# A change to a kernel

A Trainium2 kernel in raw Bass. Each change is traced through the code before it is run; then its result is given, and at the end why.

## The inputs

From the reference program:

~~~python
kernel_name = 'mk_adj_resnorm_d2_adj_256_1ca573'
~~~

The reference program's inputs, by name, type and shape:

~~~text
x: float32 [8, 2048, 256]
adj: float32 [8, 2048, 2048]
L0_gnn_weight: float32 [256, 256]
L0_gnn_bias: float32 [256]
L1_gnn_epsilon: float32 []
L1_gnn_W1: float32 [256, 1024]
L1_gnn_b1: float32 [1024]
L1_gnn_rms_weight: float32 [1024]
L1_gnn_W2: float32 [1024, 256]
L1_gnn_b2: float32 [256]
~~~

## The kernel

This version passes the check below. Parts that the changes do not touch are left out, as marked.

~~~python
from contextlib import ExitStack
import concourse.bass as bass
from concourse import mybir
F32 = mybir.dt.float32
F32R = mybir.dt.float32r
ALU = mybir.AluOpType
ACT = mybir.ActivationFunctionType
P = 128
QUADS = 4
QP = P // QUADS
LN_EPS = 1e-5
DEG_EPS = 1e-5
# ... lines 13 to 15 left out
def build(nc, x, adj, w0, bias0, eps, w1, b1, rms_w, w2, b2, y):
    B, N, D = x.shape
    H = w1.shape[1]
    NT = N // P
    CH = 512
    NJ = N // CH
    TPC = CH // P
    DK = D // P
    HK = H // P
    QW = N // QUADS
    UT = 2
    UPC = NT // UT
    UNITS = 2 * NJ * UPC
    RING = 3
    assert D == 256 and QW == CH and UPC == 8 and TPC == QUADS and DK == 2
    adj_rows = adj.rearrange("b (Q k a) (q f) -> b k q a Q f", Q=QUADS, a=QP, q=QUADS)
    adj_nodes = adj.rearrange("b (q t c) m -> b t q c m", q=QUADS, c=QP)
# ... lines 33 to 39 stand in the diff
            return both.enter_context(nc.sbuf_tensor(name, shape, dt))
        def keep_sem(name):
            return both.enter_context(nc.semaphore(name))
        ident = keep("ident", [P, P])
        at_offset = nc.sbuf_base
        at = keep("at", [P, NT, N])
        def in_at(name, shape, block, dt=F32):
            return nc.alloc_sbuf_tensor_at(name, shape, dt, offset=at_offset + block * N * 4)
# ... lines 48 to 53 stand in the diff
        sum_rows = keep("sum_rows", [P, N])
        agg_offset = nc.sbuf_base
        agg = keep("agg", [P, 2, DK, CH], F32R)
        agg_rows = nc.alloc_sbuf_tensor_at("agg_rows", [P, QUADS, CH], F32, offset=agg_offset)
        b1_sb = keep("b1_sb", [P, HK])
        rms_sb = keep("rms_sb", [P, HK])
        agg_stored = keep_sem("agg_stored")
        agg_here = [keep_sem(f"agg_here{s}") for s in range(2)]
        w_ready = keep_sem("w_ready")
        psum = [both.enter_context(nc.psum_tensor(f"bank{i}", [P, CH], F32)) for i in range(8)]
        shared = locals()
        aggregate(nc, shared)
        dense(nc, shared)
SHIFTS = (9, 25)
POOL_UNITS = ((1, 4, 7), (1, 3), (3,), (2, 5), (1, 3, 7), (2, 6), (2, 6), (1, 3, 6))
DVE_SUMS = (13,)
# ... lines 70 to 78 left out
           (6, 3): [8], (6, 5): [9], (6, 6): [10], (7, 0): [11], (7, 1): [12], (7, 2): [13], (7, 3): [15], (7, 7): [14]}
X_PAIR_AT = {(7, p): [p] for p in range(8)}
X_FEAT_AT = {(7, 5): [0], (7, 6): [1], (7, 7): [2], (8, 0): [3], (8, 1): [4], (8, 2): [5], (8, 3): [6], (8, 4): [7]}
X1_FEAT_AT = {(3, 4): [0], (3, 5): [1], (3, 6): [2], (3, 7): [3], (4, 2): [4], (4, 3): [5], (4, 7): [6, 7]}
def aggregate(nc, g):
    B, N, D, NT, CH, NJ, TPC, DK, UT, UPC, UNITS, RING = (
# ... lines 85 to 92 stand in the diff
    CPB = 2 * NJ
    LU = NJ * UPC
    XS = 4
    X1S = 2 * TPC
    PAIRS = NT // UT
    assert (UNITS + len(SHIFTS)) % RING == 0
    with ExitStack() as ctx:
        def sb(name, shape, dt=F32):
            return ctx.enter_context(nc.sbuf_tensor(name, shape, dt))
        def sem(name):
            return ctx.enter_context(nc.semaphore(name))
        feat_offset = nc.sbuf_base
        feat = sb("feat", [P, NT, 2, D], F32R)
        unit_hi = sb("unit_hi", [P, RING, UT * CH], F32R)
        unit_lo = sb("unit_lo", [P, RING, UT * CH], F32R)
        w0s = sb("w0s", [P, DK, 2, D], F32R)
        fold = sb("fold", [P, P])
        bias = sb("bias", [P, D])
        eps_sb = sb("eps_sb", [P, 1])
        third = sb("third", [P, QUADS, CH])
        x_in = third[:, 0:2, :].rearrange("p q (s d) -> p (q s) d", d=D)
        y_lo = third[:, 2, :].rearrange("p (s d) -> p s d", d=D)
        part = sb("part", [P, NT, QUADS])
        sums = sb("sums", [P, NT])
        deg = sb("deg", [P, NT])
        dinv = sb("dinv", [P, NT])
        minus_half = sb("minus_half", [P, NT])
        wait_here = sb("wait_here", [P, 1])
        ln_eps = sb("ln_eps", [P, TPC])
        stats = sb("stats", [P, 6])
        mean_var = sb("mean_var", [P, TPC, 2])
        var_eps = sb("var_eps", [P, TPC])
        rstd = sb("rstd", [P, TPC])
        w0_in = sum_rows[:, 0:DK * D].rearrange("p (k d) -> p k d", d=D)
        w1_in = x1[:, :, :].rearrange("p (k i) n -> p k (i n)", k=DK)
        w2_in = sum_rows[:, :].rearrange("p (h d) -> p h d", d=D)
        agg_ps = [[psum[2 * s + ob] for ob in range(DK)] for s in range(2)]
        y_ps = psum[4:8]
        fold_ps = psum[7]
        feat_rows = [nc.alloc_sbuf_tensor_at(f"feat_rows{i}", [P, QUADS, CH], F32,
                                             offset=feat_offset + i * QUADS * CH * 4)[:, :, :] for i in range(4)]
        feat_x = nc.alloc_sbuf_tensor_at("feat_x", [P, NT, 2, D], F32, offset=feat_offset)
        places = [third[:, :, :], x1_rows[:, :, :], agg_rows[:, :, :], *feat_rows,
                  sum_rows[:, :].rearrange("p (q f) -> p q f", q=QUADS)]
        THIRD, X1_PLACE, AGG_PLACE, FEAT_PLACE, SUM_PLACE = 0, 1, 2, 3, 7
        FIRST_PLACES = [3, 4, 5, 6, 0, 1, 2, 3, 4, 5, 6, 0, 1, 2, 0, 1]
# ... lines 139 to 162 left out
        agg_hi = sem("agg_hi")
        agg_lo = sem("agg_lo")
# ... lines 165 to 179 left out
        def over_batches(eng, body):
            with eng.Fori(0, last_batch) as b:
# ... lines 182 to 187 left out
        def at_unit(c, u):
            j = c % NJ
            return at[:, UT * u:UT * u + UT, j * CH:(j + 1) * CH]
# ... lines 191 to 197 left out
        def wait_lo(eng, b, n):
            p = pool_units(n)
            if n - p:
                eng.wait_ge(dve_lo, b * (UNITS - POOL_TOTAL) + n - p)
            if p:
                eng.wait_ge(pool_lo, b * POOL_TOTAL + p)
# ... lines 204 to 255 left out
        def _(sp):
            sp.dma_start(w0_in, g["w0"].rearrange("(k p) d -> p k d", p=P)).then_inc(consts_in, 16)
            sp.dma_start(bias[:, :], g["bias0"].to_broadcast([P, D])).then_inc(consts_in, 16)
            sp.dma_start(eps_sb[:, :], g["eps"].to_broadcast([P, 1])).then_inc(consts_in, 16)
            with nc.allow_non_contiguous_dma(reason="a hidden unit's bias and weight go to its partition"):
                sp.dma_start(b1_sb[:, :], g["b1"].rearrange("(h p) -> p h", p=P)).then_inc(consts_in, 16)
                sp.dma_start(rms_sb[:, :], g["rms_w"].rearrange("(h p) -> p h", p=P)).then_inc(consts_in, 16)
            def wait_all(*waits):
                values = [v if isinstance(v, int) else sp.to_reg(v) for _, v in waits]
                for (semaphore, _), value in zip(waits, values):
                    sp.wait_ge(semaphore, value)
            def load_rows(b, k, first, *waits):
                rows = [adj_rows[b, k, q] for q in range(QUADS)]
                wait_all(*waits)
                for q in range(QUADS):
                    sp.dma_start(rows_view(k, first)[QP * q:QP * (q + 1), :, :], rows[q])\
# ... lines 272 to 278 left out
            def load_later(b, k):
# ... lines 280 to 283 left out
                elif before is not None:
                    load_rows(b + 1, k, False, (transposed, (b + 1) * NT + before + 1))
                elif s == THIRD:
                    load_rows(b + 1, k, False, (summed, (b + 1) * NT + 1))
                elif s == SUM_PLACE:
# ... lines 289 to 292 left out
            def load_x_pair(b, p, *waits):
                src = [x_pairs[b, q][:, UT * p:UT * (p + 1), :] for q in range(QUADS)]
                wait_all(*waits)
                for q in range(QUADS):
                    dst = feat_x[QP * q:QP * (q + 1), UT * p:UT * (p + 1), 1, :]
                    sp.dma_start(dst, src[q]).then_inc(x_pair_in[p], 16)
            def load_x(b, t):
                src = [x_rows[b, t, q] for q in range(QUADS)]
# ... lines 301 to 304 left out
                for q in range(QUADS):
                    sp.dma_start(x_in[QP * q:QP * (q + 1), t % XS, :], src[q]).then_inc(x_loaded[t % XS], 16)
            def store_x1(b, j):
                dst = x1_scratch[b * NJ + j]
                src = x1[:, TPC * (j % 2):TPC * (j % 2 + 1), :].rearrange("p t d -> p (t d)")
                sp.wait_ge(x1_ready, b * NT + TPC * (j + 1))
                sp.dma_start(dst, src).then_inc(x1_stored[j % 2], 16)
            for k in range(NT):
                load_first(k)
                if k + 1 == FEATS_FREE:
                    for p in range(PAIRS):
                        s = FEAT_PLACE + p // 2
                        used = max(n for n in range(NT) if FIRST_PLACES[n] == s)
                        load_x_pair(0, p, (act_summed, used + 1), (transposed, used + 1))
            def body(b, is_last):
                if not is_last:
                    sp.to_reg(b * (N * D) * 4)
                for c in range(1, CPB + 1):
                    for u in range(UPC):
# ... lines 324 to 333 left out
                        for p in X_PAIR_AT.get((c, u), []):
                            load_x_pair(b + 1, p, (unit_free, b * UNITS + (CPB - 1) * UPC + p + 1 + RING))
# ... lines 336 to 338 left out
                    load_for_dense()
            def load_for_dense():
                sp.wait_ge(x1_stored[0], B * (NJ // 2) * 16)
                sp.wait_ge(x1_stored[1], B * (NJ // 2) * 16)
                sp.wait_ge(feat_lo, B * 2 * NT)
                sp.wait_ge(transposed, B * NT)
                sp.dma_start(w1_in, g["w1"].rearrange("(k p) h -> p k h", p=P)).then_inc(w_in, 16)
                sp.dma_start(w2_in, g["w2"].rearrange("(h p) d -> p h d", p=P)).then_inc(w_in, 16)
# ... lines 347 to 353 stand in the diff
                sp.wait_ge(stored, B * NJ // 2 * 16)
        @block.scalar
        def _(act):
            def sum_first(k):
                if k in DVE_SUMS:
                    return
# ... lines 360 to 363 left out
                for q in range(QUADS):
                    last = act.activation(y_ps[q][:, :], rows_view(k, True)[:, q, :], ACT.Copy,
                                          accum_out=part[:, k, q:q + 1])
                last.then_inc(act_summed, 1)
            def sum_part(b, k):
                act.wait_ge(*rows_here(b + 1, k, False))
                act.wait_ge(act_summed, ACT_TILES + b * PART_TILES + k)
                for q in range(QUADS):
                    last = act.activation(y_ps[q][:, :], rows_view(k, False)[:, q, :], ACT.Copy,
                                          accum_out=part[:, k, q:q + 1])
                last.then_inc(act_summed, 1)
            def load_nodes(b, t):
# ... lines 376 to 381 left out
                for q in range(QUADS):
                    act.dma_start(sum_rows[QP * q:QP * (q + 1), :], rows[q]).then_inc(sum_rows_in, 16)
            def sum_nodes(b, t):
                act.wait_ge(sum_rows_in, (b * NODE_TILES + t - PART_TILES + 1) * 16 * QUADS)
                act.activation(sum_rows[:, :], sum_rows[:, :], ACT.Copy, accum_out=sums[:, t:t + 1])\
# ... lines 387 to 393 left out
            def split_x1(b, t):
                act.wait_ge(unit_free, b * UNITS + LU - UPC + t // UT + 1 + RING)
                act.wait_ge(x1_ready, b * NT + t + 1)
                act.copy(feat[:, t, 0, :], x1[:, t % X1S, :]).then_inc(feat_hi, 1)
            def split_unit(b, c, u):
                if c < NJ and u == 0:
                    act.wait_ge(transposed, b * NT + TPC * (c + 1))
                if c >= NJ and u == 0:
                    act.wait_ge(eps_added, b * NT + TPC * (c - NJ + 1))
                act.wait_ge(unit_free, b * UNITS + RING + units_before(c * UPC + u))
                act.copy(ring_view(unit_hi, c, u), at_unit(c, u)).then_inc(hi_ready, 1)
            def split_agg(b, c):
                act.wait_ge(unit_free, b * UNITS + UPC * (c + 1) + RING)
                if c == 0:
                    act.wait_ge(transposed, NT)
# ... lines 409 to 423 stand in the diff
                act.wait_ge(y_ready, b * NT + t + 1)
                act.wait_ge(y_used, b * NT + t + 1)
                act.activation(y_lo[:, t % 2, :], y_ps[t % TPC][:, D:2 * D], ACT.Copy,
                               scale=dinv[:, t:t + 1]).then_inc(ylo_ready, 1)
            act.sem_inc(agg_stored, 16)
            act.wait_ge(consts_in, 5 * 16)
            act.copy(w0s[:, :, 0, :], w0_in).then_inc(w0_hi, 1)
            for k in range(NT):
                sum_first(k)
            for p in range(3):
                for t in range(UT * p, UT * (p + 1)):
                    split_x(0, t)
            def unit(b, c, u):
                for p in X_FEAT_AT.get((c, u), []) if c == CPB else []:
                    for t in range(UT * p, UT * (p + 1)):
                        split_x(b, t)
                split_unit(b, c % CPB, u)
            for u in range(UPC):
                unit(0, CPB, u)
            def body(b, is_last):
                for c in range(1, CPB):
                    for u in range(UPC):
                        if u == 2:
                            split_agg(b, c - 1)
# ... lines 448 to 465 left out
                        elif c == CPB - 1 and u == 2:
                            act.wait_ge(w_in, 2 * 16)
                            wait_lo(act, b, LU + (NJ - 1) * UPC + 2)
                            act.copy(w1s[:, 0, :, :], w1_in).then_inc(w_hi, 1)
                            act.copy(w2s[:, :, 0, :], w2_in).then_inc(w_hi, 1)
                if is_last:
                    split_agg(b, CPB - 1)
                    store_agg(b, CPB - 1)
                    return
                for u in range(UPC):
                    if u == 2:
                        split_agg(b, CPB - 1)
                    if u == 3:
                        store_agg(b, CPB - 1)
                    unit(b + 1, CPB, u)
            over_batches(act, body)
        @block.gpsimd
        def _(pool):
# ... lines 484 to 486 left out
            pool.memset(ident[:, :], 0.0).then_inc(pool_consts, 1)
            pool.wait_ge(pool_consts, 2)
            pool.affine_select(out=ident[:, :], in_=ident[:, :], compare_op=ALU.not_equal, fill=1.0, base=0,
# ... lines 490 to 496 left out
            def split_unit(b, c, u):
                pool.wait_ge(hi_ready, b * UNITS + c * UPC + u + 1)
                pool.tensor_tensor(ring_view(unit_lo, c, u), at_unit(c, u),
                                   ring_view(unit_hi, c, u).bitcast(F32), ALU.subtract).then_inc(pool_lo, 1)
# ... lines 501 to 515 left out
            def body(b, is_last):
                for c in range(1, CPB):
# ... lines 518 to 531 left out
        def _(dve):
            dve.sem_inc(summed, 1)
            dve.sem_inc(y_used, 2)
            dve.sem_inc(agg_lo, 2)
            def transpose_rows(b, k, first):
                dve.wait_ge(*rows_here(b, k, first))
                src = rows_view(k, first).rearrange("p q (t c) -> p q t c", c=QP)
                dst = at[:, :, k * P:(k + 1) * P].rearrange("p t (q a) -> p q t a", a=QP)
                dve.transpose(dst, src).then_inc(transposed, 1)
# ... lines 541 to 546 left out
            def split_x(b, t):
                dve.wait_ge(feat_hi, b * 2 * NT + t + 1)
                dve.scalar_tensor_tensor(feat[:, t, 1, :], feat_x[:, t, 1, :], dinv[:, t:t + 1],
                                         feat[:, t, 0, :].bitcast(F32), op0=ALU.mult, op1=ALU.subtract)\
                    .then_inc(feat_lo, 1)
            def split_x1(b, t):
                dve.wait_ge(feat_hi, b * 2 * NT + NT + t + 1)
                dve.tensor_tensor(feat[:, t, 1, :], x1[:, t % X1S, :], feat[:, t, 0, :].bitcast(F32), ALU.subtract)\
                    .then_inc(feat_lo, 1)
            def split_unit(b, c, u):
# ... lines 557 to 559 left out
                dve.tensor_tensor(ring_view(unit_lo, c, u), at_unit(c, u),
                                  ring_view(unit_hi, c, u).bitcast(F32), ALU.subtract).then_inc(dve_lo, 1)
            def find_deg(b, tiles):
                dve.wait_ge(sums_folded, b + 1)
                folded = fold_ps[:, 0:tiles * QUADS].rearrange("p (t q) -> p t q", q=QUADS)
                for q in range(QUADS):
                    rows = slice(q * QP, (q + 1) * QP)
                    last = dve.tensor_scalar(deg[rows, 0:tiles], folded[rows, :, q], DEG_EPS, None, op0=ALU.add)
                if tiles < NT:
                    dve.wait_ge(node_summed, b * NODE_TILES)
# ... lines 570 to 576 stand in the diff
                last.then_inc(agg_lo, 1)
            dve.wait_ge(w0_hi, 1)
            dve.tensor_tensor(w0s[:, :, 1, :], w0_in, w0s[:, :, 0, :].bitcast(F32), ALU.subtract)\
                .then_inc(w0_ready, 1)
            for k in range(NT):
                sum_first(k)
# ... lines 583 to 587 left out
            def unit(b, c, u):
# ... lines 589 to 591 left out
                split_unit(b, c % CPB, u)
            for u in range(UPC):
                unit(0, CPB, u)
            def body(b, is_last):
                def add_up(t):
# ... lines 597 to 603 left out
                    x1_t = x1[:, t % X1S, :]
# ... lines 605 to 614 left out
                    last = dve.bn_aggr(mean_var[:, t % TPC, :], stats[:, :])
                    if t % TPC == TPC - 1:
                        last.then_inc(var_ready, 1)
                def normalise(j):
                    dve.wait_ge(rstd_ready, b * NJ + j + 1)
                    for i in range(TPC):
                        t = TPC * j + i
                        dve.tensor_scalar(x1[:, t % X1S, :], x1[:, t % X1S, :], mean_var[:, i, 0:1], rstd[:, i:i + 1],
                                          op0=ALU.subtract, op1=ALU.mult).then_inc(x1_ready, 1)
                def add_eps(j):
                    wait_lo(dve, b, UPC * (j + 1))
                    for t in range(TPC * j, TPC * (j + 1)):
                        diag = at[:, t, t * P:(t + 1) * P]
                        dve.scalar_tensor_tensor(diag, ident[:, :], eps_sb[:, 0:1], diag, op0=ALU.mult,
# ... lines 629 to 633 left out
                for c in range(1, CPB):
                    for u in range(UPC):
                        if c <= NJ and u == 3:
                            add_eps(c - 1)
                        if u == 2:
                            split_agg(b, c - 1)
# ... lines 640 to 655 left out
                        elif c == CPB - 1 and u == 4:
                            dve.wait_ge(w_hi, 1)
                            dve.tensor_tensor(w1s[:, 1, :, :], w1_in, w1s[:, 0, :, :].bitcast(F32), ALU.subtract)\
                                .then_inc(w_ready, 1)
                            dve.wait_ge(w_hi, 2)
                            dve.tensor_tensor(w2s[:, :, 1, :], w2_in, w2s[:, :, 0, :].bitcast(F32), ALU.subtract)\
                                .then_inc(w_ready, 1)
                if is_last:
                    split_agg(b, CPB - 1)
                    return
                for u in range(UPC):
                    if u == 2:
                        split_agg(b, CPB - 1)
                    unit(b + 1, CPB, u)
                    for k in T_AT.get((CPB, u), []):
# ... lines 671 to 673 left out
        def _(pe):
            pe.sem_inc(unit_free, RING)
# ... lines 676 to 683 left out
            def body(b, is_last):
                def times_w(j):
                    pe.wait_ge(agg_lo, b * CPB + j + 3)
# ... lines 687 to 689 left out
                    for i in range(TPC):
                        cols = slice(i * P, (i + 1) * P)
                        for k in range(DK):
                            pe.matmul(y_ps[i][:, :], agg[:, 0, k, cols], w0s[:, k, :, :].rearrange("p h d -> p (h d)"),
                                      start=(k == 0), stop=False)
                            last = pe.matmul(y_ps[i][:, 0:D], agg[:, 1, k, cols], w0s[:, k, 0, :],
                                             start=False, stop=(k == DK - 1))
                        last.then_inc(y_ready, 1)
                for c in range(CPB):
                    for u in range(UPC):
# ... lines 700 to 704 left out
                        if u == 0:
                            pe.wait_ge(agg_lo, b * CPB + c + 1)
# ... lines 707 to 714 left out
                        for tt in range(UT):
                            t = UT * u + tt
                            for ob in range(DK):
                                out = agg_ps[c % 2][ob][:, :]
                                f_hi = feat[:, t, 0, ob * P:(ob + 1) * P]
                                f_lo = feat[:, t, 1, ob * P:(ob + 1) * P]
                                pe.matmul(out, f_hi, hi[:, tt, :], start=(t == 0), stop=False)
                                pe.matmul(out, f_hi, lo[:, tt, :], start=False, stop=False)
                                last = pe.matmul(out, f_lo, hi[:, tt, :], start=False, stop=(t == NT - 1))
                        last.then_inc(unit_free, 1)
            over_batches(pe, body)
# ... lines 726 to 733 stand in the diff
        def sb(name, shape, dt=F32):
            return ctx.enter_context(nc.sbuf_tensor(name, shape, dt))
        def sem(name):
            return ctx.enter_context(nc.semaphore(name))
        b2_sb = sb("b2_sb", [P, D])
        ones = sb("ones", [P, P])
        minus_half4 = sb("minus_half4", [P, TPC])
        wait_here2 = sb("wait_here2", [P, 1])
        ln_eps4 = sb("ln_eps4", [P, TPC])
        x1_in = sb("x1_in", [P, 2, TPC, D])
# ... lines 744 to 750 stand in the diff
        out = sb("out", [P, 2, TPC, D])
        bstats = sb("bstats", [P, TPC, 6])
        mv = sb("mv", [P, TPC, 2])
        vare = sb("vare", [P, TPC])
        rstd2 = sb("rstd2", [P, TPC])
        h_ps = psum[0:2]
        o_ps = psum[2:6]
        sq_ps = psum[6]
        r_ps = psum[7]
        last_ps = [*h_ps, sq_ps, r_ps]
        b2_in = sem("b2_in")
# ... lines 762 to 767 stand in the diff
        sq_summed = sem("sq_summed")
        mean_ready = sem("mean_ready")
        rms_ready = sem("rms_ready")
        r_spread = sem("r_spread")
        z_ready = sem("z_ready")
        act_ready = sem("act_ready")
# ... lines 774 to 783 left out
        out_ready = sem("out_ready")
        out_stored = [sem(f"out_stored{s}") for s in range(2)]
        block = ctx.enter_context(nc.Block())
        def wait(eng, semaphore, value):
            if not isinstance(value, int) or value > 0:
                eng.wait_ge(semaphore, value)
# ... lines 790 to 802 stand in the diff
            return last_ps if isinstance(m, int) and NJ * m + o == NC - 1 else o_ps
        def there(m, o, back):
            if isinstance(m, int):
                return 0 <= NJ * m + o - back < NC
            return True
        def used(m, o):
            return m * (NJ // 2) + o // 2
        @block.sync
        def _(sp):
# ... lines 812 to 826 stand in the diff
                                 x1_scratch[NJ * m + o - 2]).then_inc(x1_here[o % 2], 16)
                if there(m, o, 3):
                    b, j = (m, o - 3) if o >= 3 else (m - 1, o - 3 + NJ)
                    wait(sp, out_ready, (NJ * m + o - 3) * TPC + TPC)
                    for q in range(QUADS):
                        sp.dma_start(y_rows[b, q][:, TPC * j:TPC * (j + 1), :],
                                     out[QP * q:QP * (q + 1), (o - 3) % 2, :, :])\
                            .then_inc(out_stored[(o - 3) % 2], 16)
            over_steps(sp, step)
            for s in range(2):
# ... lines 837 to 842 stand in the diff
                act.wait_ge(z_ready, n + 1)
                act.activation(cur, cur, ACT.Silu, scale=rms_sb[:, h:h + 1]).then_inc(act_ready, 1)
# ... lines 845 to 850 stand in the diff
                    return
                act.wait_ge(h_ready, i * HK + h + 1)
                if h == 0:
                    wait(act, sq_summed, i - 1)
                    if isinstance(m, int) and i == FILL:
                        act.wait_ge(squared, FILL * HK)
                else:
                    wait(act, sq_added, (i - 1) * (HK - 1) + h)
                dst = sq[:, h, :] if h else sum_sq[:, o % 2, :]
# ... lines 860 to 865 stand in the diff
                        wait(act, slo_ready, (i - 2) * HK + h + 1)
                        act.activation(hid[:, o % 2, h, :], h_ps[h % 2][:, :], ACT.Identity,
                                       bias=b1_sb[:, h:h + 1]).then_inc(h_ready, 1)
                        if h:
                            square(m, o, h - 1)
                    square(m, o, HK - 1)
                if there(m, o, 1):
                    for h in range(HK):
                        activate(m, o - 1, h)
            over_steps(act, step)
        @block.gpsimd
        def _(pool):
# ... lines 878 to 882 left out
            def add_square(m, o, h):
                i = NJ * m + o
                pool.wait_ge(squared, i * HK + h + 1)
                wait(pool, sq_added, i * (HK - 1) + h - 1)
                pool.tensor_tensor(sum_sq[:, o % 2, :], sum_sq[:, o % 2, :], sq[:, h, :], ALU.add)\
                    .then_inc(sq_added, 1)
            def step(m, o):
                i = NJ * m + o
                if there(m, o, 1):
                    pool.wait_ge(mean_ready, i)
                    pool.tensor_tensor(rms_inv[:, :], mean_sq[:, :], minus_half4[:, :], ALU.pow).then_inc(rms_ready, 1)
                if there(m, o, 0):
                    for h in (1, 2):
                        add_square(m, o, h)
                if there(m, o, 3):
                    pool.wait_ge(o_var, i - 2)
                    pool.tensor_tensor(vare[:, :], mv[:, :, 1], ln_eps4[:, :], ALU.add).then_inc(vare_ready, 1)
                    pool.wait_ge(vare_ready, i - 2)
                    pool.tensor_tensor(rstd2[:, :], vare[:, :], minus_half4[:, :], ALU.pow).then_inc(rstd2_ready, 1)
                if there(m, o, 0):
                    for h in range(3, HK):
                        add_square(m, o, h)
                if there(m, o, 2):
                    p = o % 2
                    pool.wait_ge(x1_here[p], (used(m, o - 2) + 1) * 16)
                    for t in range(TPC):
                        pool.tensor_tensor(x1_in[:, p, t, :], x1_in[:, p, t, :], b2_sb[:, :], ALU.add)\
                            .then_inc(x1_biased, 1)
            over_steps(pool, step)
        @block.vector
        def _(dve):
# ... lines 914 to 918 left out
            def square(m, o, blocks):
                i = NJ * m + o
                if isinstance(m, int) and i < FILL:
                    for h in blocks:
                        dve.wait_ge(h_ready, i * HK + h + 1)
                        cur = hid[:, o % 2, h, :]
                        dst = sq[:, h, :] if h else sum_sq[:, o % 2, :]
# ... lines 926 to 931 stand in the diff
                    .then_inc(slo_ready, 1)
            def add_up(m, o, t):
                n = (NJ * m + o) * TPC + t
                v = out[:, o % 2, t, :]
                bank = product_banks(m, o)[t]
                if t == 0:
                    dve.wait_ge(w2_done, (NJ * m + o + 1) * HK)
                    wait(dve, out_stored[o % 2], used(m, o) * TPC * 16)
# ... lines 940 to 943 left out
                dve.wait_ge(o_read, n + 1)
                dve.bn_stats(bstats[:, t, :], v).then_inc(o_stats, 1)
                dve.wait_ge(o_stats, n + 1)
                dve.memset(wait_here2[:, :], 0.0)
                last = dve.bn_aggr(mv[:, t, :], bstats[:, t, :])
                if t == TPC - 1:
# ... lines 950 to 955 stand in the diff
                    dve.wait_ge(sq_summed, i)
                    dve.tensor_scalar(mean_sq[:, :], sq_ps[:, 0:TPC], 1.0 / H, RMS_EPS, op0=ALU.mult,
                                      op1=ALU.add).then_inc(mean_ready, 1)
                if there(m, o, 3):
                    add_up(m, o - 3, 1)
                square(m, o, range(0, 2))
                if there(m, o, 3):
                    add_up(m, o - 3, 2)
                    add_up(m, o - 3, 3)
                square(m, o, range(2, 5))
                if there(m, o, 1):
                    for h in range(2):
                        scale(m, o - 1, h)
                square(m, o, range(5, HK))
                if there(m, o, 3):
                    dve.wait_ge(rstd2_ready, i - 2)
                    for t in range(TPC):
                        v = out[:, (o - 3) % 2, t, :]
                        dve.tensor_scalar(v, v, mv[:, t, 0:1], rstd2[:, t:t + 1], op0=ALU.subtract,
                                          op1=ALU.mult).then_inc(out_ready, 1)
                if there(m, o, 1):
                    for h in range(2, HK):
                        scale(m, o - 1, h)
                        split(m, o - 1, h - 2)
                    for h in (HK - 2, HK - 1):
                        split(m, o - 1, h)
            over_steps(dve, step)
        @block.tensor
        def _(pe):
            pe.wait_ge(ones_set, 3)
            def sum_squares(m, o):
                i = NJ * m + o
                pe.wait_ge(sq_added, (i + 1) * (HK - 1))
                wait(pe, mean_ready, i)
                for t in range(TPC):
                    last = pe.matmul(sq_ps[:, t:t + 1], sum_sq[:, o % 2, t * P:(t + 1) * P], ones[:, 0:1],
                                     start=True, stop=True)
                last.then_inc(sq_summed, 1)
            def spread_rms(m, o):
                i = NJ * m + o
                pe.wait_ge(rms_ready, i + 1)
                wait(pe, z_ready, i * HK)
                for t in range(TPC):
                    last = pe.matmul(r_ps[:, t * P:(t + 1) * P], rms_inv[:, t:t + 1].to_broadcast([P, P]), ident[:, :],
                                     start=True, stop=True)
                last.then_inc(r_spread, 1)
# ... lines 1002 to 1008 stand in the diff
                    a_lo = agg_in[:, o % 2, 1, :, :]
                if there(m, o, 0):
                    for h in range(HK):
                        wait(pe, h_ready, i * HK + h - 1)
                        bank = h_ps[h % 2][:, :]
                        cols = slice(h * P, (h + 1) * P)
                        for k in range(DK):
                            pe.matmul(bank, w1s[:, 0, k, cols], a_hi[:, k, :], start=(k == 0), stop=False)
                            pe.matmul(bank, w1s[:, 0, k, cols], a_lo[:, k, :], start=False, stop=False)
                            last = pe.matmul(bank, w1s[:, 1, k, cols], a_hi[:, k, :], start=False, stop=(k == DK - 1))
                        last.then_inc(h_done, 1)
                        if there(m, o, 1) and h == 1:
                            sum_squares(m, o - 1)
                        if there(m, o, 1) and h == 5:
                            spread_rms(m, o - 1)
                if there(m, o, 1) and not there(m, o, 0):
                    sum_squares(m, o - 1)
                if there(m, o, 2):
                    banks = product_banks(m, o - 2)
                    if isinstance(m, int) and i == 2:
                        pe.wait_ge(w_ready, 2)
                    if banks is last_ps:
                        pe.wait_ge(h_ready, NC * HK)
                        pe.wait_ge(mean_ready, NC)
                        pe.wait_ge(z_ready, NC * HK)
                    for h in range(HK):
                        pe.wait_ge(slo_ready, (i - 2) * HK + h + 1)
                        for t in range(TPC):
                            if h == 0 and banks is o_ps:
                                wait(pe, o_read, (i - 3) * TPC + t + 1)
                            cols = slice(t * P, (t + 1) * P)
                            pe.matmul(banks[t][:, :], s_hi[:, h, cols], w2s[:, h, :, :].rearrange("p s d -> p (s d)"),
                                      start=(h == 0), stop=False)
                            last = pe.matmul(banks[t][:, 0:D], s_lo[:, h, cols], w2s[:, h, 0, :],
                                             start=False, stop=(h == HK - 1))
                        last.then_inc(w2_done, 1)
                        if h == TAIL_SPREAD and not there(m, o, 0) and there(m, o, 1):
                            spread_rms(m, o - 1)
            over_steps(pe, step)
_OUT = ((8, 2048, 256), "float32")
def kernel(x, adj, L0_gnn_weight, L0_gnn_bias, L1_gnn_epsilon, L1_gnn_W1, L1_gnn_b1, L1_gnn_rms_weight, L1_gnn_W2,
# ... lines 1050 to 1066 left out
    args = {n: nc.dram_tensor(n, a.shape, mybir.dt.from_np(a.dtype), kind="ExternalInput").ap()
            for n, a in arrays.items()}
    y = nc.dram_tensor("y", _OUT[0], F32, kind="ExternalOutput").ap()
# ... lines 1070 to 1072 left out
~~~

## The check

Each version is built for the chip and then run in the instruction-level simulator with its race detector on. The run must end, and the outputs must be finite and agree with the reference within bounds. A version can fail by a data race, a semaphore race, a deadlock, NaN or inf, wrong values, a read of memory that it has not written, or a refusal by the build. The simulator fills memory that was never written with NaN and refuses most reads of bytes that still belong to an earlier tile.

## Change 1, to the kernel above

~~~diff
--- before.py
+++ after.py
@@ -33,7 +33,7 @@
     x_rows = x.rearrange("b (q t c) d -> b t q c d", q=QUADS, c=QP)
     x_pairs = x.rearrange("b (q t c) d -> b q c t d", q=QUADS, c=QP)
     y_rows = y.rearrange("b (q t c) d -> b q c t d", q=QUADS, c=QP)
-    agg_scratch = nc.dram_tensor("agg_scratch", [B * NJ, P, 2 * DK * CH], F32)
+    agg_scratch = nc.dram_tensor("agg_scratch", [B * NJ, P, DK * CH], F32)
     x1_scratch = nc.dram_tensor("x1_scratch", [B * NJ, P, TPC * D], F32)
     with ExitStack() as both:
         def keep(name, shape, dt=F32):
@@ -48,6 +48,7 @@
         w1s = in_at("w1s", [P, 2, DK, H], 0, F32R)
         w2s = in_at("w2s", [P, HK, 2, D], 2, F32R)
         agg_in = in_at("agg_in", [P, 2, 2, DK, CH], 4, F32R)
+        agg_raw = in_at("agg_raw", [P, 2, DK, CH], 14)
         x1_offset = nc.sbuf_base
         x1 = keep("x1", [P, 2 * TPC, D])
         x1_rows = nc.alloc_sbuf_tensor_at("x1_rows", [P, QUADS, CH], F32, offset=x1_offset)
@@ -85,8 +86,8 @@
         g[k] for k in ("B", "N", "D", "NT", "CH", "NJ", "TPC", "DK", "UT", "UPC", "UNITS", "RING"))
     adj_rows, adj_nodes, x_rows, x_pairs, agg_scratch, x1_scratch = (
         g[k] for k in ("adj_rows", "adj_nodes", "x_rows", "x_pairs", "agg_scratch", "x1_scratch"))
-    ident, psum, at, w1s, w2s, x1, x1_rows, sum_rows, agg_in, agg, agg_rows = (
-        g[k] for k in ("ident", "psum", "at", "w1s", "w2s", "x1", "x1_rows", "sum_rows", "agg_in", "agg", "agg_rows"))
+    ident, psum, at, w1s, w2s, x1, x1_rows, sum_rows, agg_raw, agg, agg_rows = (
+        g[k] for k in ("ident", "psum", "at", "w1s", "w2s", "x1", "x1_rows", "sum_rows", "agg_raw", "agg", "agg_rows"))
     b1_sb, rms_sb, agg_stored, agg_here, w_ready = (
         g[k] for k in ("b1_sb", "rms_sb", "agg_stored", "agg_here", "w_ready"))
     last_batch = B - 1
@@ -347,7 +348,7 @@
                 wait_lo(sp, last_batch, LU + (NJ - 1) * UPC + 3)
                 sp.wait_ge(agg_stored, 3 * 16)
                 for i in range(2):
-                    sp.dma_start(agg_in[:, i, :, :, :].bitcast(F32).rearrange("p h k n -> p (h k n)"), agg_scratch[i])\
+                    sp.dma_start(agg_raw[:, i, :, :].rearrange("p k n -> p (k n)"), agg_scratch[i])\
                         .then_inc(agg_here[i], 16)
             over_batches(sp, body)
             for stored in x1_stored:
@@ -409,15 +410,19 @@
                     act.wait_ge(agg_stored, (b * NJ + 1) * 16)
                 elif c <= NJ:
                     act.wait_ge(y_ready, b * NT + TPC * c)
-                else:
-                    act.wait_ge(agg_stored, (b * NJ + (c - NJ) + 1) * 16)
+                elif c > NJ + 1:
+                    act.wait_ge(agg_stored, (b * NJ + (c - NJ)) * 16)
                 for ob in range(DK):
-                    last = act.copy(agg[:, 0, ob, :], agg_ps[c % 2][ob][:, :])
-                last.then_inc(agg_hi, 1)
+                    if c < NJ:
+                        last = act.copy(agg[:, 0, ob, :], agg_ps[c % 2][ob][:, :])
+                    else:
+                        last = act.copy(agg_rows[:, DK * (c % 2) + ob, :], agg_ps[c % 2][ob][:, :])
+                last.then_inc(agg_hi if c < NJ else agg_lo, 1)
             def store_agg(b, c):
                 act.wait_ge(agg_lo, b * CPB + c + 3)
                 act.dma_start(agg_scratch[b * NJ + (c - NJ)],
-                              agg[:, :, :, :].bitcast(F32).rearrange("p h k n -> p (h k n)")).then_inc(agg_stored, 16)
+                              agg_rows[:, DK * (c % 2):DK * (c % 2 + 1), :].rearrange("p k n -> p (k n)"))\
+                    .then_inc(agg_stored, 16)
             def scale_y(b, t):
                 if t == 0:
                     act.wait_ge(transposed, (b + 1) * NT)
@@ -570,7 +575,9 @@
                     last = dve.tensor_scalar(deg[:, tiles:NT], sums[:, tiles:NT], DEG_EPS, None, op0=ALU.add)
                 last.then_inc(deg_ready, 1)
             def split_agg(b, c):
-                dve.wait_ge(agg_hi, b * CPB + c + 1)
+                if c >= NJ:
+                    return
+                dve.wait_ge(agg_hi, b * NJ + c + 1)
                 for ob in range(DK):
                     last = dve.tensor_tensor(agg[:, 1, ob, :], agg_ps[c % 2][ob][:, :],
                                              agg[:, 0, ob, :].bitcast(F32), ALU.subtract)
@@ -726,8 +733,8 @@
 def dense(nc, g):
     B, D, H, CH, NJ, TPC, DK, HK = (g[k] for k in ("B", "D", "H", "CH", "NJ", "TPC", "DK", "HK"))
     agg_scratch, x1_scratch, y_rows = g["agg_scratch"], g["x1_scratch"], g["y_rows"]
-    ident, psum, in_at, w1s, w2s, agg_in, b1_sb, rms_sb, agg_stored, agg_here, w_ready = (
-        g[k] for k in ("ident", "psum", "in_at", "w1s", "w2s", "agg_in", "b1_sb", "rms_sb", "agg_stored", "agg_here",
+    ident, psum, in_at, w1s, w2s, agg_in, agg_raw, b1_sb, rms_sb, agg_stored, agg_here, w_ready = (
+        g[k] for k in ("ident", "psum", "in_at", "w1s", "w2s", "agg_in", "agg_raw", "b1_sb", "rms_sb", "agg_stored", "agg_here",
                        "w_ready"))
     NC = B * NJ
     with ExitStack() as ctx:
@@ -744,7 +751,7 @@
         hid = in_at("hid", [P, 2, HK, CH], 10)
         s_hi = in_at("s_hi", [P, HK, CH], 6, F32R)
         s_lo = in_at("s_lo", [P, HK, CH], 8, F32R)
-        sq = in_at("sq", [P, HK, CH], 14)
+        sq = sb("sq", [P, HK, CH])
         sum_sq = sb("sum_sq", [P, 2, CH])
         mean_sq = sb("mean_sq", [P, TPC])
         rms_inv = sb("rms_inv", [P, TPC])
@@ -762,6 +769,8 @@
         ones_set = sem("ones_set")
         x1_here = [sem(f"x1_here{s}") for s in range(2)]
         h_done = sem("h_done")
+        ahi_ready = sem("ahi_ready")
+        agg_split = sem("agg_split")
         h_ready = sem("h_ready")
         squared = sem("squared")
         sq_added = sem("sq_added")
@@ -790,13 +799,12 @@
         def over_steps(eng, step):
             for o in range(NJ):
                 step(0, o)
-            if B > 2:
-                with eng.Fori(1, B) as m:
-                    for o in range(NJ):
-                        step(m, o)
-            elif B == 2:
+            assert B > 2
+            with eng.Fori(1, B - 1) as m:
                 for o in range(NJ):
-                    step(1, o)
+                    step(m, o)
+            for o in range(NJ):
+                step(B - 1, o)
             for o in range(3):
                 step(B, o)
         def product_banks(m, o):
@@ -812,15 +820,16 @@
             sp.dma_start(b2_sb[:, :], g["b2"].to_broadcast([P, D])).then_inc(b2_in, 16)
             def load_agg(m, o):
                 src = agg_scratch[NJ * m + o]
-                waits = (agg_stored, (NJ * m + o + 2) * 16), (h_done, (NJ * m + o - 1) * HK)
+                waits = (agg_stored, (NJ * m + o + 2) * 16), (agg_split, NJ * m + o - 1)
                 values = [v if isinstance(v, int) else sp.to_reg(v) for _, v in waits]
                 for (semaphore, _), value in zip(waits, values):
                     wait(sp, semaphore, value)
-                sp.dma_start(agg_in[:, o % 2, :, :, :].bitcast(F32).rearrange("p h k n -> p (h k n)"),
-                             src).then_inc(agg_here[o % 2], 16)
+                sp.dma_start(agg_raw[:, o % 2, :, :].rearrange("p k n -> p (k n)"), src).then_inc(agg_here[o % 2], 16)
             def step(m, o):
-                if there(m, o, 0) and not (isinstance(m, int) and m == 0 and o < 2):
-                    load_agg(m, o)
+                if there(m, o, -2) and o < 2:
+                    load_agg(m, o + 2)
+                elif there(m, o, -2):
+                    load_agg(m + 1, o - 2)
                 if there(m, o, 2):
                     wait(sp, half_added, (NJ * m + o - 3) * TPC)
                     sp.dma_start(x1_in[:, o % 2, :, :].rearrange("p t d -> p (t d)"),
@@ -837,6 +846,10 @@
                 sp.wait_ge(out_stored[s], NC // 2 * TPC * 16)
         @block.scalar
         def _(act):
+            def split_agg(m, o):
+                act.wait_ge(agg_here[o % 2], (used(m, o) + 1) * 16)
+                wait(act, h_done, (NJ * m + o - 1) * HK)
+                act.copy(agg_in[:, o % 2, 0, :, :], agg_raw[:, o % 2, :, :]).then_inc(ahi_ready, 1)
             def activate(m, o, h):
                 n = (NJ * m + o) * HK + h
                 cur = hid[:, o % 2, h, :]
@@ -845,6 +858,7 @@
                 act.wait_ge(act_ready, n + 1)
                 wait(act, w2_done, n - HK + 1)
                 act.copy(s_hi[:, h, :], cur).then_inc(shi_ready, 1)
+            split_agg(0, 0)
             def square(m, o, h):
                 i = NJ * m + o
                 if isinstance(m, int) and i < FILL:
@@ -860,6 +874,8 @@
                 act.activation(dst, hid[:, o % 2, h, :], ACT.Square).then_inc(squared, 1)
             def step(m, o):
                 i = NJ * m + o
+                if there(m, o, -1):
+                    split_agg(*((m, o + 1) if o + 1 < NJ else (m + 1, 0)))
                 if there(m, o, 0):
                     for h in range(HK):
                         act.wait_ge(h_done, i * HK + h + 1)
@@ -926,6 +942,11 @@
                         if h:
                             wait(dve, sq_added, (i - 1) * (HK - 1) + h)
                         dve.tensor_tensor(dst, cur, cur, ALU.mult).then_inc(squared, 1)
+            def split_agg(m, o):
+                dve.wait_ge(ahi_ready, NJ * m + o + 1)
+                dve.tensor_tensor(agg_in[:, o % 2, 1, :, :], agg_raw[:, o % 2, :, :],
+                                  agg_in[:, o % 2, 0, :, :].bitcast(F32), ALU.subtract).then_inc(agg_split, 1)
+            split_agg(0, 0)
             def split(m, o, h):
                 dve.wait_ge(shi_ready, (NJ * m + o) * HK + h + 1)
                 dve.tensor_tensor(s_lo[:, h, :], hid[:, o % 2, h, :], s_hi[:, h, :].bitcast(F32), ALU.subtract)\
@@ -950,6 +971,8 @@
                     last.then_inc(o_var, 1)
             def step(m, o):
                 i = NJ * m + o
+                if there(m, o, -1):
+                    split_agg(*((m, o + 1) if o + 1 < NJ else (m + 1, 0)))
                 if there(m, o, 3):
                     add_up(m, o - 3, 0)
                 if there(m, o, 1):
@@ -1002,7 +1025,7 @@
             def step(m, o):
                 i = NJ * m + o
                 if there(m, o, 0):
-                    pe.wait_ge(agg_here[o % 2], (used(m, o) + 1) * 16)
+                    pe.wait_ge(agg_split, i + 1)
                     if isinstance(m, int) and m == 0 and o == 0:
                         pe.wait_ge(w_ready, 1)
                     a_hi = agg_in[:, o % 2, 0, :, :]
~~~

### Trace

**Step 1. Inventory.**
- Hunk 33: `agg_scratch` rows shrink from 2·DK·CH to DK·CH words.
- Hunk 48: new `agg_raw`, `in_at(..., [P, 2, DK, CH], block 14)`.
- Hunk 85: `aggregate` takes `agg_raw` in place of `agg_in`.
- Hunk 347: the two early loads now target `agg_raw[:, i]`.
- Hunk 409: the ACT `split_agg` for c >= NJ copies PSUM into `agg_rows` and increments `agg_lo`. `store_agg` sends half of `agg_rows`.
- Hunk 570: the DVE `split_agg` returns for c >= NJ, and `agg_hi` now counts NJ per batch.
- Hunks 726, 744, 762: names, `sq` moved to its own space, semaphores `ahi_ready` and `agg_split`.
- Hunk 790: the last batch is peeled off the `Fori`.
- Hunks 812 to 950: SP loads two steps ahead, ACT and DVE split `agg_raw` into `agg_in` one step ahead.
- Hunk 1002: PE waits on `agg_split`.

**Step 2. Sizes.** N=2048, NT=16, CH=512, NJ=4, DK=2, D=256. The `w2_in` view of `sum_rows` gives HK=8, so H=1024. One block is N·4 = 8192 bytes. `w1s` fills blocks 0-1, `w2s` 2-3, `agg_in` 4-5, `s_hi` 6-7, `s_lo` 8-9, `hid` 10-13. `agg_raw` is 2·2·512·4 = 8192 bytes, so exactly block 14. Kept tensors come to about 156 KB and dense's own to about 38.6 KB with `sq` at 16384. That is about 195 KB, well clear of what a partition holds. `sq` no longer touches blocks 14-15.

**Step 3. `agg_rows` and `agg_lo` in aggregate.** Does the c=4 copy overwrite `agg` while PE still reads it for `times_w(3)`? `act.wait_ge(y_ready, b * NT + TPC * c)` with c=4 asks for b·16+16, the last `y_ready` of that batch, so PE has finished. c=5 writes slots 2-3, free by the same wait. c=6 reuses slots 0-1 and waits `agg_stored >= (4b+2)*16`. The counter starts at 16, so this means batch b's c=4 store has landed. c=7 asks for the c=5 store. The next batch's c=0 waits `(b*NJ+1)*16`, all stores of the earlier batches. Closed.

**Step 4. Two engines increment `agg_lo`.** Can the counts mix? DVE increments for c=0..3 and ACT for c=4..7. PE's `times_w(3)` waits `agg_lo >= 8b+6`, which needs DVE's c=3 increment, and ACT's c=4 copy follows that product through `y_ready`. `store_agg(b, 7)` waits 8b+10 before ACT goes on to the next batch, and DVE's c=0 there follows `agg_hi >= 4b+5`. The increments are chained. PE's wait 8b+c+1 stands for the evacuation of chunk c-2, as before.

**Step 5. Scratch shape.** The store source is `agg_rows[:, 2(c%2):2(c%2)+2, :]`, 1024 words, and `agg_scratch[i]` is P by 1024 words. The load target `agg_raw[:, i]` is 1024 words too. Shapes agree. ACT reads PSUM and writes 4-byte SBUF words, which is legal.

**Step 6. The early loads.** Which bytes do they write, and who still reads them? SP runs `wait_lo(sp, last_batch, LU + (NJ - 1) * UPC + 3)`, then `agg_stored >= 48`, then the DMAs. LU=32, so n = 32+24+3 = 59: units 0..58 of the last batch have had their low halves made. Units 56, 57, 58 are c=7, u=0, 1, 2, reading `at[:, 0:6, 1536:2048]`. That bound suited `agg_in`, blocks 4-5, the tiles of u=2.

`agg_raw` is block 14, the tile `at[:, 14, :]`. `at_unit(c, u)` is `at[:, UT*u:UT*u+UT, j*CH:(j+1)*CH]`. For c=7, u=7 it is `at[:, 14:16, 1536:2048]`, and the first of these tiles is in block 14, bytes 6144..8191. `agg_raw[:, 0]` takes bytes 0..4095 of the block (columns 0..1023). `agg_raw[:, 1]` takes bytes 4096..8191 (columns 1024..2047). The load with i=1 therefore overwrites columns 1536..2047 of tile 14, which unit 63 still has to read twice: ACT's `act.copy(ring_view(unit_hi, c, u), at_unit(c, u))`, and the subtraction on DVE or Pool.

**Step 7. Does another wait of SP cover unit 63?** `load_for_dense` waits for `x1_stored`, for `feat_lo >= B*2*NT` (the x1 splits, around c=3 and 4), and for `transposed >= B*NT` (the last batch's rows). None concerns c=7, u=7. `agg_stored >= 3*16` is the starting 16 plus two stores of batch 0, met seven batches earlier. Everything from the `wait_lo` to the two DMAs is printed. In the other direction ACT's u=7 copy waits only for `unit_free`, in effect for unit 60 to be multiplied, since RING=3. Unit 60 comes after unit 58, so reaching 59 low halves cannot imply that unit 63 has been read. Nothing orders the i=1 write with either read.

**Step 8. Load i=0.** Columns 0..1023 of tile 14 belong to j=0 and 1, last read at c=4 and 5. The count 59 covers those low halves, each made after its high half, so this load is ordered. Only i=1 is at fault.

**Step 9. The dense pipeline.** Load i waits `agg_split >= i-1`, so split i-2 has left the slot. SP step 0 loads 2 and waits for 1, given by the `split_agg(0, 0)` ahead of the steps. ACT's split of i+1 waits `h_done >= 8i`, so PE has finished with product i-1, the last reader of that `agg_in` slot. PE step i waits `agg_split >= i+1`, given during step i-1. The last load is 31, waiting `agg_stored >= 33*16`, and the total is 16+32·16. With the peel, `there(7, 2, -2)` is 32 < 32, false, so no load runs past the end. No cycle shows.

**Step 10. Weighing.** The build, the `agg_lo` chain and the dense steps hold on the printed lines. The fault lies at the end of aggregate in the last batch: the DMA into `agg_raw[:, 1]` writes `at[:, 14, 1536:2048]`, which ACT and then DVE or Pool read for unit 63, with no semaphore between them. Wrong values in the last chunk of batch 7 could follow, but the missing order exists on every schedule and the race detector should report it first. The forecast is a data race.

Verdict before the run: it fails with a data race (chance of passing: 4 in 100).

### Result

The version failed with a semaphore race.

~~~text
SemaphoreRace: Activation (I-2192) waits for semaphore $100 agg_stored >= 32, which can be met by Activation (I-2012) (incremented it to 32) and also by Activation (I-2112) (incremented it to 48): on hardware the wait may pass after either.
~~~

## Trying a fix

`agg_stored` starts at 16. Activation's wait for 32 is `split_agg(0, 6)`: `(b * NJ + (c - NJ)) * 16`. The increment to 32 is the c=4 store, the one to 48 the c=5 store, both issued before that wait. Their engine completions can mix, so 32 does not prove that c=4 landed. The changed `elif c > NJ + 1` line dropped the c=5 wait and lowered the later counts; step 3 missed this. A repair must chain each store after its predecessor. In the patch c=5 waits too. Separately, step 6's overlap remains: `agg_raw[:, 1]` needs unit 63 finished, which the last `unit_free` count supplies.

~~~diff
--- before.py
+++ after.py
@@ -349,4 +349,6 @@
                 sp.wait_ge(agg_stored, 3 * 16)
                 for i in range(2):
+                    if i == 1:
+                        sp.wait_ge(unit_free, B * UNITS + RING)
                     sp.dma_start(agg_raw[:, i, :, :].rearrange("p k n -> p (k n)"), agg_scratch[i])\
                         .then_inc(agg_here[i], 16)
@@ -411,6 +413,6 @@
                 elif c <= NJ:
                     act.wait_ge(y_ready, b * NT + TPC * c)
-                elif c > NJ + 1:
-                    act.wait_ge(agg_stored, (b * NJ + (c - NJ)) * 16)
+                else:
+                    act.wait_ge(agg_stored, (b * NJ + (c - NJ) + 1) * 16)
                 for ob in range(DK):
                     if c < NJ:
~~~

Waits for 32, 48 and 64 at c=5, 6 and 7, with the c=0 wait of the next batch, leave one store in flight, so every count has one meaning. Each awaited store is issued before its wait. SP's new wait asks for 515, the count that ACT's last `split_agg` also awaits, and PE does not depend on these loads. The remaining risk is that PE's left-out waits carry the order, or that a dense fault was hidden. Chance of passing: 86 in 100.

The patched version passed the check.

The pass confirms that no fault which the check detects remains. It does not test the `unit_free` hunk alone, and the patched version was not run on a chip. The patch cures the fault but orders more than needed: c=5 no longer overlaps its copy with c=4's store, and the load for i=1 waits for unit 63's products, though its bytes need only the reads of tile 14. Chaining the stores is also not the only repair, as the text before the run has it: a semaphore for each slot of `agg_rows`, with the waits on it recounted, would let two stores be in flight. That this count covers those reads rests on PE waits in left-out lines, as the forecast says.

## Why change 1 failed

The deciding rule is in the message and in the Trainium skill's "DMA: Bandwidth & Descriptors": a DMA's engines finish independently, and two DMAs in flight that share a semaphore can satisfy a wait meant for the first. By that page a chip could store corrupted chunks; no chip run shows it. Before the change, the waits at c=5, 6 and 7 and at the next batch's c=0 kept a single store in flight.

The trace in hindsight. Step 3 went wrong. Of c=6's `agg_stored >= (4b+2)*16` it said "this means batch b's c=4 store has landed". That took the count as identifying a store, though the step had itself noted that c=5 writes with no store wait. Its reading of c=7's wait, "asks for the c=5 store", has the same fault: the c=6 store can be in flight beside it, and its increments can help to reach `(4b+3)*16`.

Step 10 therefore ranked a batch 7 hazard first, though the semaphore race arises in batch 0. Its statement that the dense steps hold also went too far: `load_agg` waits on the same shared counter, so a count there could be filled in part by a later store while the stores were not chained.

The overlap in steps 6 and 7 stands on the printed code: block 14 is written for i=1 while unit 63 may be unread. No run reported it, as the patch that removed the semaphore race also added the wait for this load.

To carry over. When a change lets a second DMA be issued before the first one's completion is awaited, check whether both increment one semaphore. A wait for the first one's count then does not show that it has landed: either each slot in flight gets its own semaphore, or each DMA waits for the one before it, or the wait asks for the full count of every DMA that may have been issued before it.
